# A change to a kernel

A Trainium2 kernel in raw Bass. Each change is traced through the code before it is run; then its result is given, and at the end why.

## The inputs

From the reference program:

~~~python
kernel_name = 'mk_xattn_ffn_d2_seqx_r4_1ad2f1'
~~~

The reference program's inputs, by name, type and shape:

~~~text
x: float32 [32, 256, 256]
ctx_768: float32 [32, 77, 192]
L0_xattn_Wq: float32 [256, 1024]
L0_xattn_Wk: float32 [192, 1024]
L0_xattn_Wv: float32 [192, 1024]
L0_xattn_Wo: float32 [1024, 256]
L0_xattn_bo: float32 [256]
L0_ffn_w_gate: int32 [768, 256]
L0_ffn_w_up: int32 [768, 256]
L0_ffn_w_down: int32 [256, 768]
L1_xattn_Wq: float32 [256, 1024]
L1_xattn_Wk: float32 [192, 1024]
L1_xattn_Wv: float32 [192, 1024]
L1_xattn_Wo: float32 [1024, 256]
L1_xattn_bo: float32 [256]
L1_ffn_rhs: float32 [256, 256]
~~~

## The kernel

This version passes the check below. Parts that the changes do not touch are left out, as marked.

~~~python
from contextlib import ExitStack
import numpy as np
import concourse.bass as bass
from concourse import mybir
ALU = mybir.AluOpType
ACT = mybir.ActivationFunctionType
F32 = mybir.dt.float32
F32R = mybir.dt.float32r
F16 = mybir.dt.float16
BF16 = mybir.dt.bfloat16
I32 = mybir.dt.int32
AX_X = mybir.AxisListType.X
P = 128
HEADS, DH = 16, 64
UNITS = 4
# ... lines 16 to 20 left out
def xattn_ffn_kernel(nc, x, ctx, wq0, wk0, wv0, wo0, bo0, w_gate, w_up, w_down,
                     wq1, wk1, wv1, wo1, bo1, rhs, out):
    B, NQ, D = x.shape
    NK, DC = ctx.shape[1], ctx.shape[2]
    INNER = HEADS * DH
    HID = w_gate.shape[0]
    QT = NQ // P
    KT = D // P
    MT = INNER // P
    HC = HID // P
# ... lines 31 to 36 left out
    NG = TOK // GRP
    SUB = [(0, P), (P, P), (2 * P, HG - 2 * P)]
    VR = (GRP + P - 1) // P
    SUBV = [(t * P, min(P, GRP - t * P)) for t in range(VR)]
# ... lines 41 to 43 left out
    W_UP = 64.0
# ... lines 45 to 49 left out
    with stack:
        def sb(name, shape, dt, where=stack):
            return where.enter_context(nc.sbuf_tensor(name, shape, dt))
        def sem(name):
            return stack.enter_context(nc.semaphore(name))
# ... lines 55 to 57 left out
        nrm_d = nc.dram_tensor("mid_n", (B, NQ, D), F32).ap()
# ... lines 59 to 62 left out
        wq_h = [sb(f"wq_h{l}", [P, KT, INNER], F16) for l in range(2)]
        wq_l = [sb(f"wq_l{l}", [P, KT, INNER], F16) for l in range(2)]
# ... lines 65 to 71 stand in the diff
        wdT = sb("wdT", [P, HC, D], F16)
        rhs_q = sb("rhs_q", [P, KT, D], F16)
        rhs_sb = sb("rhs_sb", [P, D], F32)
        x_pair = sb("x_pair", [P, 2, QT * D], F32)
        x_in, xn = (x_pair[:, i, :].rearrange("p (t d) -> p t d", d=D) for i in range(2))
        st1 = sb("st1", [P, QT, 6], F32)
        mv1 = sb("mv1", [P, QT, 2], F32)
        ve1 = sb("ve1", [P, QT], F32)
        rs1 = sb("rs1", [P, QT], F32)
        psum = stack.enter_context(nc.psum_tensor("psum", [P, 8, 512], F32))
# ... lines 82 to 91 left out
        OA = psum[:, 5, :].rearrange("p (t d) -> p t d", d=D)
# ... lines 93 to 135 left out
        s_pick, s_split = sem("s_pick"), sem("s_split")
# ... lines 137 to 173 left out
        s_kvf = sem("s_kvf")
        s_sk = [sem(f"s_sk{i}") for i in range(2)]
        s_sv = [sem(f"s_sv{t}") for t in range(VR)]
        HALVES = INNER // 512
        KVL = 2 * MT + VR * HALVES
        KVT = 2 * KVL
        RING = 4
        assert KVT % RING == 0
        LATE_AT = ((0, 0), (0, 1), (0, 2), (0, 3), (1, 1), (1, 3), (2, 0), (2, 1))
        LATE = len(LATE_AT)
        LATE_BASE = NG * KVT - LATE
        LATE_T = VR - LATE // HALVES
# ... lines 186 to 207 left out
        def after(eng, s, count):
            if not (isinstance(count, int) and count <= 0):
                eng.wait_ge(s, count)
# ... lines 211 to 248 left out
        def product(pe, o, w, x, halved, **flags):
            if not halved:
                return pe.matmul(o, w, x, **flags)
            for b in range(2):
                last = pe.matmul(o[b * DH:(b + 1) * DH], w[:, b * DH:(b + 1) * DH], x, **flags)
            return last
# ... lines 255 to 264 left out
        def high(act, dst, src, scale=1.0):
            return act.activation(dst, src, ACT.Copy, scale=scale)
# ... lines 267 to 274 left out
        def low(dve, dst, src, hi):
            return dve.tensor_tensor(dst, src, hi, ALU.subtract)
# ... lines 277 to 279 left out
        def normalise_rows(dve, k, dst, src, mv, rs, count, s_done):
            dve.wait_ge(s_inv[k], count)
            dve.sem_inc(s_stgo[k], 1)
            for t in range(QT):
                dve.tensor_scalar(dst[:, t, :], src[:, t, :], mv[:, t, 0:1], rs[:, t:t + 1], ALU.subtract,
                                  ALU.mult).then_inc(s_done, 1)
        def spreads(dve, src, st, s_done):
            for t in range(QT):
                dve.bn_stats(st[:, t, :], src[:, t, :]).then_inc(s_done, 1)
        def moments(dve, k, st, mv, ve, s_spread, s_done, b):
            dve.wait_ge(s_spread, QT * (b + 1))
            dve.sem_inc(s_stgo[k], 1)
            for t in range(QT):
                dve.bn_aggr(mv[:, t, :], st[:, t, :]).then_inc(s_done, 1)
            dve.wait_ge(s_done, QT * (b + 1))
            dve.tensor_scalar(ve[:, :], mv[:, :, 1], EPS, None, ALU.add).then_inc(s_var[k], 1)
# ... lines 296 to 298 left out
        def inverse(pool, k, ve, rs, count):
            pool.wait_ge(s_var[k], count)
            pool.tensor_tensor(rs[:, :], ve[:, :], half_neg[:, :], ALU.pow).then_inc(s_inv[k], 1)
        def shift(pool, k, mv, rs, count):
            pool.tensor_scalar(nmr[k][:, :], mv[:, :, 0], -1.0, None, ALU.mult).then_inc(s_neg[k], 1)
            pool.wait_ge(s_inv[k], count)
            pool.wait_ge(s_neg[k], count)
            pool.tensor_tensor(nmr[k][:, :], nmr[k][:, :], rs[:, :], ALU.mult).then_inc(s_nmr[k], 1)
# ... lines 307 to 313 left out
        with nc.Block() as block:
# ... lines 315 to 408 left out
            def _(pool):
# ... lines 410 to 459 left out
                pool.dma_start(rhs_raw[:, :].rearrange("p (t d) -> p t d", d=D),
                               rhs.rearrange("(t p) d -> p t d", p=P)).then_inc(s_rr, 16)
                def split_bias():
                    pool.memset(pick[:, :], 0.0).then_inc(s_pick, 1)
                    for r in range(3):
                        pool.wait_ge(s_pick, r + 1)
                        pool.memset(pick[r * 32:r * 32 + 1, :], 1.0).then_inc(s_pick, 1)
# ... lines 467 to 485 stand in the diff
                pool.tensor_tensor(ve1[:, :], mv1[:, :, 1], eps[:, :], ALU.add).then_inc(s_ve, 1)
                pool.wait_ge(s_ve, 1)
                pool.tensor_tensor(rs1[:, :], ve1[:, :], half_neg[:, :], ALU.pow).then_inc(s_rs, 1)
                inverse(pool, 0, ve1, rs1, 1)
                shift(pool, 0, mv1, rs1, 1)
            @block.scalar
            def _(act):
                def kv_high(j):
                    act.wait_ge(s_k[j], 16 * len(kv_items[j][0]))
                    act.activation(kv_items[j][1], kv_raw[j], ACT.Copy, scale=W_UP).then_inc(s_kh, 1)
# ... lines 496 to 774 left out
        x_res = sb("x_res", [P, QT, D], F32)
# ... lines 776 to 784 left out
        x1 = [sb(f"x1_{i}", [P, QT, D], F32) for i in range(2)]
        st2, st3 = (sb(f"st{i}", [P, QT, 6], F32) for i in (2, 3))
        mv2, mv3 = (sb(f"mv{i}", [P, QT, 2], F32) for i in (2, 3))
        rs2, rs3 = (sb(f"rs{i}", [P, QT], F32) for i in (2, 3))
        ve2, ve3 = (sb(f"ve{i}", [P, QT], F32) for i in (2, 3))
        yn = sb("yn", [P, QT, D], F32)
        x2 = sb("x2", [P, QT, D], F32)
        x216 = sb("x216", [P, QT, 2, D], F16)
# ... lines 793 to 802 left out
        q_a = sb("q_a", [P, QT, D], F32)
        q_i = sb("q_i", [P, QT, D], F16)
        qiT = sb("qiT", [P, KT, NQ], F16)
        ya = sb("ya", [P, QT, D], F32)
# ... lines 807 to 813 stand in the diff
        s_s, s_m, s_e, s_r = sem("s_s"), sem("s_m"), sem("s_e"), sem("s_r")
# ... lines 815 to 817 left out
        s_st2, s_mv2, s_x2 = sem("s_st2"), sem("s_mv2"), sem("s_x2")
        s_st3, s_mv3, s_yn = sem("s_st3"), sem("s_mv3"), sem("s_yn")
        s_x216h, s_x216l, s_x2d = sem("s_x216h"), sem("s_x216l"), sem("s_x2d")
        s_g, s_th, s_sg, s_hf, s_hh = sem("s_g"), sem("s_th"), sem("s_sg"), sem("s_hf"), sem("s_hh")
        s_hlp, s_hld = sem("s_hlp"), sem("s_hld")
# ... lines 823 to 844 left out
        LOW_DVE = (1, 4)
        LOW_POOL = tuple(c for c in range(HC) if c not in LOW_DVE)
        def uses(lay):
            out = []
            for u in range(UNITS):
# ... lines 850 to 874 stand in the diff
            if kind == "q":
                return s_ql, UNITS * h + k + 3
            if kind == "turned_x":
                return s_xl, 1 if isinstance(h, int) and h < 0 else h + 3 - B
# ... lines 879 to 885 stand in the diff
        kinds, place = {}, 1
# ... lines 887 to 915 left out
        with nc.Block() as block:
            @block.sync
            def _(sp):
# ... lines 919 to 922 left out
                def store_late_values(t):
                    t0, rows = SUBV[t]
# ... lines 925 to 935 left out
                def turn_second_rows(b):
                    sp.wait_ge(s_x216l, b + 1)
                    after(sp, s_g, HC * b)
                    sp.dma_start_transpose(x2T[:, :, :, :, :].rearrange("p t r k q -> p (t r k) q"),
                                           x216[:, :, :, :].rearrange("p t r d -> p (t r d)")).then_inc(s_x2d, 16)
# ... lines 941 to 950 left out
                def body(h, like, lay, plan, odd):
# ... lines 952 to 965 left out
                    for u in range(UNITS):
                        turning = lay[(u - 1) // UNITS] is not None
                        if u == 0 and lay[-1] is not None:
# ... lines 969 to 971 left out
                            sp.dma_start(x_res[:, :, :], batch_of(x_src[lay[-1]], b_res)).then_inc(s_xr, 16)
# ... lines 973 to 984 left out
                        if u == 1 and lay[0] is not None:
                            after(sp, s_pv, n - 2)
                            load_values(0, at_own, lay[0])
                        if u == 3 and lay[0] is not None:
                            after(sp, s_pv, n)
                            load_values(1, at_own, lay[0])
# ... lines 991 to 1000 stand in the diff
                            after(sp, s_xt, h + 3 - B)
# ... lines 1002 to 1019 left out
            def _(pe):
                def scores(k, u, k_need):
# ... lines 1022 to 1027 left out
                    for t in range(QT):
                        for a in range(PPU):
                            at = slice((t * PPU + a) * NK, (t * PPU + a + 1) * NK)
                            for q, (w, part) in enumerate(terms):
                                done = (t, a, q) == (QT - 1, PPU - 1, len(terms) - 1)
                                for b in range(2):
                                    rows = slice(b * DH, (b + 1) * DH)
# ... lines 1035 to 1039 left out
                def project(k, u, l):
                    pe.wait_ge(s_ol, k + 1)
                    for t in range(QT):
                        for a in range(PPU):
                            ts, m = slice(t * P, (t + 1) * P), u * PPU + a
                            for q, (oo, ww) in enumerate(((oT_h[u % 2], wo_h[l]), (oT_l[u % 2], wo_h[l]),
                                                          (oT_h[u % 2], wo_l[l]))):
                                first = u == 0 and t == 0 and a == 0 and q == 0
# ... lines 1048 to 1055 stand in the diff
                def weigh_values(k, u, v_need, p_need, o):
                    pe.wait_ge(s_vb[u // 2], v_need)
                    if o is OV:
                        after(pe, s_ol, k)
# ... lines 1060 to 1072 left out
                def gate_up(c, o):
                    for a, w in ((0, wgT), (1, wuT)):
                        oo = o[:, a, :].rearrange("p (t q) -> p t q", q=P)
                        terms = [(k, part) for k in range(KT) for part in range(2)]
                        for q, (k, part) in enumerate(terms):
                            last = product(pe, oo, w[:, k, c * P:(c + 1) * P], x2T[:, :, part, k, :], True,
                                           start=(q == 0), stop=(q == len(terms) - 1))
                    last.then_inc(s_g, 1)
                def down(t, o):
                    terms = [(c, hh) for c in range(HC) for hh in (hT_h, hT_l)]
                    for q, (c, hh) in enumerate(terms):
                        last = product(pe, o[:, 0, :], hh[:, c, t * P:(t + 1) * P], wdT[:, c, :], True, start=(q == 0),
                                       stop=(q == len(terms) - 1))
                    last.then_inc(s_d, 1)
# ... lines 1087 to 1091 left out
                def late_values(e):
                    if e >= 2:
                        pe.wait_ge(s_kvf, RING + LATE_BASE + e - 1)
                    t0, rows = SUBV[LATE_T + e // HALVES]
# ... lines 1096 to 1102 left out
                def body(h, like, lay, plan, odd):
                    n = UNITS * h
                    def bank(*use):
                        where, before = plan[use]
                        if before is not None:
                            pe.wait_ge(*released(before[0], h + before[1]))
                        return RG[where]
# ... lines 1110 to 1124 stand in the diff
                            if u == 2 and lay[1] == 1:
                                pe.wait_ge(s_xl, h + 3 - B)
                            queries(pe, (u + 2) % UNITS, lay[(u + 2) // UNITS], like + (u + 2) // UNITS, bank("q", u), True)
                        if u == 3 and lay[-2] == 1:
# ... lines 1129 to 1141 stand in the diff
                        if four is not None:
# ... lines 1143 to 1159 stand in the diff
                        if three is not None and (like, u) != (NB, 2):
                            weigh_values(n + u - 3, (u - 3) % UNITS, 16 * (h + (u - 3) // UNITS + 1),
# ... lines 1162 to 1167 left out
                pe.wait_ge(s_split, 7)
                bodies(pe, body, (1, 1))
            @block.scalar
            def _(act):
                def body(h, like, lay, plan, odd):
                    n = UNITS * h
                    def bank(*use):
                        return RG[plan[use][0]]
                    def tanh_gate(c, b):
                        k = HC * b + c
                        act.wait_ge(s_g, k + 1)
                        after(act, s_sg, k - 1)
                        act.activation(th[:, c % 2, :], bank("gu", c)[:, 0, :], ACT.Tanh,
                                       scale=G_SCALE).then_inc(s_th, 1)
                    def high_hidden(c, b):
                        act.wait_ge(s_hf, HC * b + c + 1)
                        if c == 0:
                            after(act, s_d, QT * b)
                        high(act, hT_h[:, c, :], hf[:, c % 2, :]).then_inc(s_hh, 1)
                    def high_probabilities(v, t):
# ... lines 1188 to 1190 left out
                        high(act, p16[v % 2][:, t, 0, :, 0:NK], pr[:, t, :, :]).then_inc(s_ph, 1)
                    def exponentials(k, i, t):
                        act.wait_ge(s_m, QT * k + t + 1)
                        after(act, s_p, QT * (k - 2) + t + 1)
                        for b in range(HPU):
                            last = act.activation(ex[i][:, t, b, :], SC[:, t, b * NK:(b + 1) * NK], ACT.Exp,
                                                  bias=nmax[i][:, t, b:b + 1], accum_out=den[i][:, t, b:b + 1])
# ... lines 1198 to 1210 stand in the diff
                        if (like, u) == (NB, 0):
# ... lines 1212 to 1215 left out
                        if late_tile(like, u) is not None:
                            e = late_tile(like, u)
                            if e % HALVES == 0:
                                act.wait_ge(s_sv[LATE_T + e // HALVES], 16 * 2 * (2 * NG - 1))
# ... lines 1220 to 1228 stand in the diff
                            high(act, qT_h[(u + 1) % 2][:, :, :], RG[(u + 1) % 2], Q_DOWN).then_inc(s_qh, 1)
                        if u == 2 and lay[-2] == 1 and like <= NB:
                            act.wait_ge(s_li, h - 1 - B)
                            after(act, s_qi, h - 2 - B)
# ... lines 1233 to 1272 stand in the diff
                def body(h, like, lay, plan, odd):
                    n = UNITS * h
                    def bank(*use):
                        return RG[plan[use][0]]
                    def sigmoid_gate(c, b):
                        dve.wait_ge(s_th, HC * b + c + 1)
                        dve.scalar_tensor_tensor(out=sg[:, c % 2, :], in0=th[:, c % 2, :], scalar=1.0,
                                                 in1=bank("gu", c)[:, 0, :], op0=ALU.add,
                                                 op1=ALU.mult).then_inc(s_sg, 1)
                    def hidden(c, b):
                        o = bank("gu", c)
                        dve.wait_ge(s_sg, HC * b + c + 1)
                        if c == 1:
                            after(dve, s_hlp, len(LOW_POOL) * b)
                        elif c >= 2 and c - 2 in LOW_POOL:
                            dve.wait_ge(s_hlp, len(LOW_POOL) * b + LOW_POOL.index(c - 2) + 1)
                        dve.scalar_tensor_tensor(out=hf[:, c % 2, :], in0=o[:, 1, :], scalar=HID_SCALE,
                                                 in1=sg[:, c % 2, :], op0=ALU.mult, op1=ALU.mult).then_inc(s_hf, 1)
                    def low_hidden(c, b):
                        dve.wait_ge(s_hh, HC * b + c + 1)
                        low(dve, hT_l[:, c, :], hf[:, c % 2, :], hT_h[:, c, :]).then_inc(s_hld, 1)
                    def out_rows(t):
# ... lines 1295 to 1297 left out
                        dve.scalar_tensor_tensor(out=y[:, t, :], in0=bank("down", t)[:, 0, :], scalar=FFN_SCALE,
                                                 in1=x1[odd][:, t, :], op0=ALU.mult,
                                                 op1=ALU.add).then_inc(s_yd, 1)
                    def quantising_scale(g):
                        dve.wait_ge(s_am, g + 1)
                        dve.tensor_scalar(lsc[:, :], am_n[:, :] if like == NB + 1 else am[:, :, 0], 1e-12, 1.0 / INT8_MAX, ALU.max,
                                          ALU.mult).then_inc(s_ls, 1)
# ... lines 1305 to 1310 left out
                    def reciprocals(k, i, t):
# ... lines 1312 to 1320 stand in the diff
                            low_rows(dve, h + 2)
                        if lay[(u - 1) // UNITS] is not None:
# ... lines 1323 to 1333 stand in the diff
                            dve.tensor_scalar(q_i[:, :, :], q_a[:, :, :], MAGIC + INT8_MAX, MAGIC,
# ... lines 1335 to 1340 stand in the diff
                            e = late_tile(like, u)
                            dve.wait_ge(s_kvh, LATE_BASE + e + 1)
# ... lines 1343 to 1352 stand in the diff
                        if u == 2 and lay[2] == 0:
                            moments(dve, 0, st1, mv1, ve1, s_st, s_mv, h + 2)
                        if u == 2 and lay[0] is not None and lay[-2] == 0:
                            reciprocals(n + u, u % 2, 0)
# ... lines 1357 to 1362 stand in the diff
                            moments(dve, 1, st2, mv2, ve2, s_st2, s_mv2, h - 2)
                        if u == 0 and like == NB + 1:
                            for t in range(QT):
                                dve.tensor_scalar(x2[:, t, :], x1[1 - odd][:, t, :], mv2[:, t, 0:1], None,
                                                  ALU.subtract).then_inc(s_x2, 1)
                            dve.wait_ge(s_x2, QT * (h - 1))
                            dve.tensor_reduce(am[:, :, 0], x2[:, :, :], AX_X, ALU.max,
# ... lines 1370 to 1372 left out
                            dve.tensor_tensor(am_n[:, :], am[:, :, 0], rs2[:, :], ALU.mult).then_inc(s_am, 1)
                            quantising_scale(h - 2 - B)
                            dve.wait_ge(s_li, h - 1 - B)
                            dve.tensor_tensor(step_n[:, :], linv[:, :], rs2[:, :], ALU.mult).then_inc(s_end, 1)
                            dve.wait_ge(s_end, 2)
                            for t in range(QT):
                                dve.tensor_scalar(q_a[:, t, :], x2[:, t, :], step_n[:, t:t + 1], MAGIC, ALU.mult,
# ... lines 1380 to 1398 stand in the diff
                                dve.scalar_tensor_tensor(out=ya[:, t, :], in0=bank("quant", t)[:, 0, :],
                                                         scalar=lsc[:, t:t + 1], in1=rhs_sb[:, :], op0=ALU.mult,
                                                         op1=ALU.mult).then_inc(s_ya, 1)
                        if u == 1 and lay[1] == 1:
                            dve.wait_ge(s_xh, h + 3 - B)
                            low(dve, turned_rows(like + 1, 1),
                                bank("turned_x", 0).rearrange("p k (t q) -> p t k q", q=P),
                                turned_rows(like + 1, 0)).then_inc(s_xl, 1)
                        if u == 1 and lay[-2] == 1 and like <= NB:
                            dve.wait_ge(s_x2, QT * (h - 1))
# ... lines 1409 to 1414 stand in the diff
                            dve.tensor_scalar(qiT[:, :, :], as_f16(bank("turned_q", 0)), -INT8_MAX, None,
# ... lines 1416 to 1432 stand in the diff
                            dve.tensor_tensor(yo[:, :, :], ya[:, :, :], x1[1 - odd][:, :, :], ALU.add).then_inc(s_ysum, 1)
# ... lines 1434 to 1446 stand in the diff
                            dve.scalar_tensor_tensor(out=x1[odd][:, :, :], in0=OA, scalar=O_DOWN, in1=x_res[:, :, :],
                                                     op0=ALU.mult, op1=ALU.add).then_inc(s_x1, 1)
                bodies(dve, body)
            @block.gpsimd
            def _(pool):
                def body(h, like, lay, plan, odd):
                    def low_hidden(c, b):
                        pool.wait_ge(s_hh, HC * b + c + 1)
                        pool.tensor_tensor(hT_l[:, c, :], hf[:, c % 2, :], hT_h[:, c, :],
                                           ALU.subtract).then_inc(s_hlp, 1)
                    def weights_of(b, v, t):
# ... lines 1458 to 1460 left out
                        after(pool, s_pl, QT * (k - 1) + t + 1)
                        r = rden[i][:, t, :].unsqueeze(2).to_broadcast([P, HPU, NK])
                        pool.tensor_tensor(pr[:, t, :, :], ex[i][:, t, :, :], r, ALU.mult).then_inc(s_p, 1)
                    def low_of(b, v, t):
                        d = p16[v % 2]
# ... lines 1466 to 1483 stand in the diff
                            weights_of(h - 1, 3, 1)
# ... lines 1485 to 1510 stand in the diff
_INS = ['x', 'ctx_768', 'L0_xattn_Wq', 'L0_xattn_Wk', 'L0_xattn_Wv', 'L0_xattn_Wo', 'L0_xattn_bo',
# ... lines 1512 to 1514 left out
def kernel(**inputs):
# ... lines 1516 to 1521 left out
    for name in _INS:
        a = _np.ascontiguousarray(inputs[name])
        arrays[f"in_{name}_dram"] = a
        args.append(nc.dram_tensor(f"in_{name}_dram", a.shape, _mybir.dt.from_np(a.dtype), kind="ExternalInput").ap())
    for i, (shape, dtype) in enumerate(_OUTS):
        dt = _mybir.dt.from_np(_np.dtype(dtype))
        args.append(nc.dram_tensor(f"out_{i}_dram", shape, dt, kind="ExternalOutput").ap())
# ... lines 1529 to 1531 left out
~~~

## The check

Each version is built for the chip and then run in the instruction-level simulator with its race detector on. The run must end, and the outputs must be finite and agree with the reference within bounds. A version can fail by a data race, a semaphore race, a deadlock, NaN or inf, wrong values, a read of memory that it has not written, or a refusal by the build. The simulator fills memory that was never written with NaN and refuses most reads of bytes that still belong to an earlier tile.

## Change 1, to the kernel above

~~~diff
--- before.py
+++ after.py
@@ -65,7 +65,7 @@
         wo_h = [sb(f"wo_h{l}", [P, MT, D], F16) for l in range(2)]
         wo_l = [sb(f"wo_l{l}", [P, MT, D], F16) for l in range(2)]
         bo_b = sb("bo_b", [P, 2, D], F32)
-        bo_rows = sb("bo_rows", [P, 2, D], BF16)
+        bo_rows = sb("bo_rows", [P, D], BF16)
         pick = sb("pick", [P, P], BF16)
         wgT = sb("wgT", [P, KT, HID], F16)
         wuT = sb("wuT", [P, KT, HID], F16)
@@ -467,19 +467,19 @@
                     mid, rest = slice(32, 64), slice(64, P)
                     pool.wait_ge(s_pick, 4)
                     pool.wait_ge(s_bo, 32)
-                    pool.tensor_scalar(bo_b[:, :, :], bo_b[:, :, :], W_UP, None, ALU.mult).then_inc(s_split, 1)
+                    pool.tensor_scalar(bo_b[:, 0, :], bo_b[:, 0, :], W_UP, None, ALU.mult).then_inc(s_split, 1)
                     pool.wait_ge(s_split, 1)
-                    pool.tensor_copy(bo_rows[:, :, :], bo_b[:, :, :]).then_inc(s_split, 1)
+                    pool.tensor_copy(bo_rows[:, :], bo_b[:, 0, :]).then_inc(s_split, 1)
                     pool.wait_ge(s_split, 2)
-                    pool.tensor_tensor(bo_b[:, :, :], bo_b[:, :, :], bo_rows[:, :, :], ALU.subtract).then_inc(s_split, 1)
+                    pool.tensor_tensor(bo_b[:, 0, :], bo_b[:, 0, :], bo_rows[:, :], ALU.subtract).then_inc(s_split, 1)
                     for done, rows in ((3, mid), (4, rest)):
                         pool.wait_ge(s_split, done)
-                        pool.tensor_copy(bo_rows[rows, :, :], bo_b[rows, :, :]).then_inc(s_split, 1)
+                        pool.tensor_copy(bo_rows[rows, :], bo_b[rows, 0, :]).then_inc(s_split, 1)
                     pool.wait_ge(s_split, 5)
-                    pool.tensor_tensor(bo_b[rest, :, :], bo_b[rest, :, :], bo_rows[rest, :, :],
+                    pool.tensor_tensor(bo_b[rest, 0, :], bo_b[rest, 0, :], bo_rows[rest, :],
                                        ALU.subtract).then_inc(s_split, 1)
                     pool.wait_ge(s_split, 6)
-                    pool.tensor_copy(bo_rows[rest, :, :], bo_b[rest, :, :]).then_inc(s_split, 1)
+                    pool.tensor_copy(bo_rows[rest, :], bo_b[rest, 0, :]).then_inc(s_split, 1)
                     pool.wait_ge(s_split, 7)
                 split_bias()
                 pool.wait_ge(s_mv, QT)
@@ -807,7 +807,7 @@
         y = sb("y", [P, QT, D], F32)
         yo = sb("yo", [P, QT, D], F32)
         s_vb = [sem(f"s_vb{g}") for g in range(2)]
-        s_xr, s_x1 = sem("s_xr"), sem("s_x1")
+        s_xr, s_xb, s_x1 = sem("s_xr"), sem("s_xb"), sem("s_x1")
         s_nl = sem("s_nl")
         s_end = sem("s_end")
         s_sgo = sem("s_sgo")
@@ -850,25 +850,21 @@
                 if lay[(u + 2) // UNITS] is not None:
                     out.append(("q", u))
                 if u == 0 and lay[-3] == 0:
-                    out += [("gu", 4), ("gu", 5)]
+                    out += [("gu", 2), ("gu", 3)]
                 if u == 1:
+                    if lay[-3] == 0:
+                        out += [("gu", 4), ("gu", 5)]
                     if lay[1] == 1:
                         out.append(("turned_x", 0))
                 if u == 2:
                     if lay[-3] == 0:
-                        out.append(("down", 0))
-                    if lay[-2] == 0:
-                        out.append(("gu", 0))
-                    if lay[-3] == 0:
-                        out.append(("down", 1))
-                    if lay[-2] == 0:
-                        out.append(("gu", 1))
+                        out += [("down", 0), ("down", 1)]
                     if lay[-2] == 1:
                         out.append(("turned_q", 0))
                 if u == 3 and lay[-2] == 1:
                     out += [("quant", 0), ("quant", 1)]
                 if u == 3 and lay[-2] == 0:
-                    out += [("gu", 2), ("gu", 3)]
+                    out += [("gu", 0), ("gu", 1)]
             return out
         def released(use, h):
             kind, k = use
@@ -879,7 +875,7 @@
             if kind == "turned_q":
                 return s_qe, h - 1 - B
             if kind == "gu":
-                return s_hf, HC * (h - 2 if k < 4 else h - 3) + k + 1
+                return s_hf, HC * (h - 2 if k < 2 else h - 3) + k + 1
             if kind == "down":
                 return s_yd, QT * (h - 3) + k + 1
             return s_ya, QT * (h - 2 - B) + k + 1
@@ -991,10 +987,10 @@
                         if u == 3 and lay[-3] == 0:
                             sp.wait_ge(s_yn, QT * (h - 2))
                             sp.dma_start(batch_of(n_rows, b_mid), yn[:, :, :]).then_inc(s_ys, 16)
-                        if u == 1 and lay[-2] == 0:
-                            turn_second_rows(h - 2)
                         if turning:
                             turn_probabilities(n + u - 1, (u - 1) % UNITS, 1)
+                        if u == 2 and lay[-2] == 0:
+                            turn_second_rows(h - 2)
                         if u == 2 and lay[2] == 1:
                             sp.wait_ge(s_ys, 16 * (h + 4 - B))
                             after(sp, s_x16l, B - 1 if h + 2 == B else 0)
@@ -1048,8 +1044,8 @@
                                 last = product(pe, OA[:, t, :], oo[:, a, ts], ww[:, m, :], l == 0 or u != 1,
                                                start=first, stop=(u == UNITS - 1 and a == PPU - 1 and q == 2),
                                                skip_group_check=True)
-                        if u == 1 - l:
-                            product(pe, OA[:, t, :], pick, bo_rows[:, l, :], True, start=False, stop=False,
+                        if u == 1 and l == 0:
+                            product(pe, OA[:, t, :], pick, bo_rows[:, :], True, start=False, stop=False,
                                     skip_group_check=True)
                     if u == UNITS - 1:
                         last.then_inc(s_oa, 1)
@@ -1110,15 +1106,16 @@
                     for u in range(UNITS):
                         three, four = lay[(u - 3) // UNITS], lay[-1]
                         if u == 0 and lay[-3] == 0:
+                            gate_up(2, bank("gu", 2))
+                        if u == 1 and lay[-3] == 0:
                             gate_up(4, bank("gu", 4))
                         if lay[0] is not None:
                             scores(n + u, u, 32 * (h + 1))
                         if u == 3 and lay[-2] == 0:
-                            gate_up(2, bank("gu", 2))
-                        if u == 2 and lay[-3] == 0:
-                            pe.wait_ge(s_hlp, len(LOW_POOL) * (h - 2))
-                            pe.wait_ge(s_hld, len(LOW_DVE) * (h - 2))
-                            down(0, bank("down", 0))
+                            pe.wait_ge(s_x2d, 16 * (h - 1))
+                            if like == 2:
+                                pe.wait_ge(s_kvf, RING + LATE_BASE + LATE - 1)
+                            gate_up(0, bank("gu", 0))
                         if ("q", u) in plan:
                             if u == 2 and lay[1] == 0:
                                 pe.wait_ge(s_xd, 16 * (h + 1))
@@ -1129,13 +1126,21 @@
                             pe.wait_ge(s_qe, h - 1 - B)
                             for t in range(QT):
                                 quantised(t, bank("quant", t))
+                        if u == 2 and lay[-3] == 0:
+                            pe.wait_ge(s_hlp, len(LOW_POOL) * (h - 2))
+                            pe.wait_ge(s_hld, len(LOW_DVE) * (h - 2))
+                            down(0, bank("down", 0))
                         if u == 0 and lay[-3] == 0:
+                            gate_up(3, bank("gu", 3))
+                        if u == 1 and lay[-3] == 0:
                             gate_up(5, bank("gu", 5))
                         if u == 1 and lay[1] == 1:
                             pe.wait_ge(s_nl, 16 * (h + 2 - B))
                             turn(pe, bank("turned_x", 0), xn).then_inc(s_xt, 1)
                         if u == 3 and lay[-2] == 0:
-                            gate_up(3, bank("gu", 3))
+                            if like == 2:
+                                pe.wait_ge(s_kvf, RING + LATE_BASE + LATE)
+                            gate_up(1, bank("gu", 1))
                         if (like, u) == (NB, 2):
                             weigh_values(n + u - 3, (u - 3) % UNITS, 16 * (h + (u - 3) // UNITS + 1),
                                          32 * (h + (u - 3) // UNITS + 1), OV_END)
@@ -1143,17 +1148,8 @@
                             if u == 0:
                                 after(pe, s_x1, h - 1)
                             project(n + u - 4, u, four)
-                        if u == 2 and lay[-2] == 0:
-                            pe.wait_ge(s_x2d, 16 * (h - 1))
-                            if like == 2:
-                                pe.wait_ge(s_kvf, RING + LATE_BASE + LATE - 1)
-                            gate_up(0, bank("gu", 0))
                         if u == 2 and lay[-3] == 0:
                             down(1, bank("down", 1))
-                        if u == 2 and lay[-2] == 0:
-                            if like == 2:
-                                pe.wait_ge(s_kvf, RING + LATE_BASE + LATE)
-                            gate_up(1, bank("gu", 1))
                         if u == 2 and lay[-2] == 1:
                             pe.wait_ge(s_qi, h - 1 - B)
                             turn(pe, as_f16(bank("turned_q", 0)), q_i).then_inc(s_qt, 1)
@@ -1198,13 +1194,13 @@
                         last.then_inc(s_e, 1)
                     for u in range(UNITS):
                         if u == 0 and lay[-3] == 0:
-                            high_hidden(3, h - 3)
+                            high_hidden(0, h - 3)
+                        if u == 1 and lay[-3] == 0:
+                            high_hidden(2, h - 3)
+                        if u == 2 and lay[-3] == 0:
+                            high_hidden(5, h - 3)
                         if u == 3 and lay[2] == 0:
                             cast_rows(act, h + 2)
-                        if u == 3 and lay[-2] == 0:
-                            high_hidden(0, h - 2)
-                        if u == 3 and lay[-2] == 0:
-                            high_hidden(1, h - 2)
                         if lay[-1] is not None:
                             act.wait_ge(s_pv, n + u - 3)
                             high(act, oT_h[u % 2][:, :, :], weighed(like, u)).then_inc(s_oh, 1)
@@ -1220,9 +1216,9 @@
                             act.wait_ge(s_kv, LATE_BASE + e + 1)
                             high(act, late_place(0, e), late_bank(e), O_DOWN).then_inc(s_kvh, 1)
                         if u == 0 and lay[-3] == 0:
+                            tanh_gate(2, h - 3)
+                        if u == 1 and lay[-3] == 0:
                             tanh_gate(4, h - 3)
-                        if u == 1 and lay[-3] == 0:
-                            high_hidden(4, h - 3)
                         if lay[(u + 1) // UNITS] is not None:
                             act.wait_ge(s_q, n + u + 2)
                             after(act, s_s, QT * (n + u))
@@ -1233,40 +1229,38 @@
                             for t in range(QT):
                                 act.activation(q_a[:, t, :], x2[:, t, :], ACT.Copy, scale=linv[:, t:t + 1],
                                                bias=MAGIC).then_inc(s_qa, 1)
-                        if u == 1 and lay[-3] == 0:
-                            tanh_gate(5, h - 3)
                         if lay[0] is not None:
                             exponentials(n + u, u % 2, 0)
+                        if u == 0 and lay[-3] == 0:
+                            high_hidden(1, h - 3)
+                            tanh_gate(3, h - 3)
+                        if u == 1 and lay[-3] == 0:
+                            high_hidden(3, h - 3)
+                            tanh_gate(5, h - 3)
                         if u == 1 and lay[1] == 1:
                             act.wait_ge(s_xt, h + 3 - B)
                             high(act, turned_rows(like + 1, 0),
                                  bank("turned_x", 0).rearrange("p k (t q) -> p t k q", q=P)).then_inc(s_xh, 1)
                         if u == 3 and lay[-2] == 0:
-                            tanh_gate(2, h - 2)
+                            tanh_gate(0, h - 2)
                         if u == 3 and lay[-3] == 0:
                             act.wait_ge(s_nmr[2], h - 2)
                             act.wait_ge(s_ys, 16 * (h - 2))
                             normalise(act, yn, y, rs3, 2, s_yn)
                         if u == 3 and lay[-2] == 0:
-                            tanh_gate(3, h - 2)
-                        if u == 1 and lay[-2] == 0:
-                            act.wait_ge(s_x2, QT * (h - 1))
-                            after(act, s_x2d, 16 * (h - 2))
-                            high(act, x216[:, :, 0, :], x2[:, :, :]).then_inc(s_x216h, 1)
+                            tanh_gate(1, h - 2)
                         if lay[0] is not None:
                             exponentials(n + u, u % 2, 1)
-                        if u == 2 and lay[-2] == 0:
-                            tanh_gate(0, h - 2)
                         if u == 2 and lay[2] == 0:
                             act.wait_ge(s_nmr[0], h + 2)
                             act.wait_ge(s_x16l, h + 1)
                             normalise(act, xn, x_in, rs1, 0, s_xn)
                         if u == 1 and lay[-3] == 0:
-                            high_hidden(5, h - 3)
-                        if u == 2 and lay[-2] == 0:
-                            tanh_gate(1, h - 2)
-                        if u == 3 and lay[-2] == 0:
-                            high_hidden(2, h - 2)
+                            high_hidden(4, h - 3)
+                        if u == 1 and lay[-2] == 0:
+                            act.wait_ge(s_x2, QT * (h - 1))
+                            after(act, s_x2d, 16 * (h - 2))
+                            high(act, x216[:, :, 0, :], x2[:, :, :]).then_inc(s_x216h, 1)
                 bodies(act, body, (1, 2))
             @block.vector
             def _(dve):
@@ -1312,9 +1306,6 @@
                         dve.wait_ge(s_e, QT * k + t + 1)
                         dve.reciprocal(rden[i][:, t, :], den[i][:, t, :]).then_inc(s_r, 1)
                     for u in range(UNITS):
-                        if u == 0 and lay[-2] == 0:
-                            dve.wait_ge(s_x1, h - 1)
-                            spreads(dve, x1[1 - odd], st2, s_st2)
                         if u == 3 and lay[-3] == 0:
                             moments(dve, 2, st3, mv3, ve3, s_st3, s_mv3, h - 3)
                         if u == 3 and lay[2] == 0:
@@ -1323,11 +1314,11 @@
                             reciprocals(n + u - 1, (u - 1) % 2, 1)
                         if lay[0] is not None:
                             maxima(n + u, u % 2, 0)
-                        if u == 0 and lay[-2] == 0:
-                            moments(dve, 1, st2, mv2, ve2, s_st2, s_mv2, h - 2)
                         if lay[-1] is not None:
                             dve.wait_ge(s_oh, n + u - 3)
                             low(dve, oT_l[u % 2][:, :, :], weighed(like, u), oT_h[u % 2][:, :, :]).then_inc(s_ol, 1)
+                        if u == 2 and lay[-3] == 0:
+                            low_hidden(4, h - 3)
                         if u == 2 and lay[-2] == 1:
                             dve.wait_ge(s_qa, QT * (h - 1 - B))
                             after(dve, s_qt, h - 2 - B)
@@ -1335,6 +1326,15 @@
                                               ALU.min, ALU.subtract).then_inc(s_qi, 1)
                         if lay[0] is not None:
                             maxima(n + u, u % 2, 1)
+                        if u == 0 and lay[-3] == 0:
+                            sigmoid_gate(2, h - 3)
+                            hidden(2, h - 3)
+                        if u == 1 and lay[-3] == 0:
+                            sigmoid_gate(4, h - 3)
+                            hidden(4, h - 3)
+                        if u == 2 and lay[-2] == 0:
+                            dve.wait_ge(s_x216h, h - 1)
+                            low(dve, x216[:, :, 1, :], x2[:, :, :], x216[:, :, 0, :]).then_inc(s_x216l, 1)
                         if u == 1 and lay[-2] == 1 and like <= NB:
                             normalise_rows(dve, 1, x2, x1[1 - odd], mv2, rs2, h - 1, s_x2)
                         if late_tile(like, u) is not None:
@@ -1343,10 +1343,6 @@
                             dve.scalar_tensor_tensor(out=late_place(1, e), in0=late_bank(e), scalar=O_DOWN,
                                                      in1=late_place(0, e), op0=ALU.mult,
                                                      op1=ALU.subtract).then_inc(s_kvf, 1)
-                        if u == 3 and lay[-2] == 0:
-                            low_hidden(1, h - 2)
-                        if u == 0 and lay[-3] == 0:
-                            sigmoid_gate(4, h - 3)
                         if u == 2 and lay[2] == 0:
                             dve.wait_ge(s_x, 16 * (h + 3))
                             spreads(dve, x_in, st1, s_st)
@@ -1357,6 +1353,21 @@
                         if lay[(u + 1) // UNITS] is not None:
                             dve.wait_ge(s_qh, n + u + 2)
                             low_q(dve, (u + 1) % 2, RG[(u + 1) % 2]).then_inc(s_ql, 1)
+                        if u == 0 and lay[-3] == 0:
+                            low_hidden(1, h - 3)
+                        if u == 0 and lay[-2] == 0:
+                            dve.wait_ge(s_x1, h - 1)
+                            spreads(dve, x1[1 - odd], st2, s_st2)
+                        if u == 0 and lay[-2] == 0:
+                            moments(dve, 1, st2, mv2, ve2, s_st2, s_mv2, h - 2)
+                        if u == 0 and lay[-3] == 0:
+                            sigmoid_gate(3, h - 3)
+                            hidden(3, h - 3)
+                        if u == 1 and lay[-2] == 0:
+                            normalise_rows(dve, 1, x2, x1[1 - odd], mv2, rs2, h - 1, s_x2)
+                        if u == 1 and lay[-3] == 0:
+                            sigmoid_gate(5, h - 3)
+                            hidden(5, h - 3)
                         if u == 0 and lay[-2] == 1:
                             dve.wait_ge(s_x1, h - 1)
                             spreads(dve, x1[1 - odd], st2, s_st2)
@@ -1380,19 +1391,6 @@
                                                   ALU.add).then_inc(s_qa, 1)
                         if u == 2 and lay[-3] == 0:
                             out_rows(0)
-                        if u == 2 and lay[-2] == 0:
-                            sigmoid_gate(0, h - 2)
-                        if u == 2 and lay[-2] == 0:
-                            hidden(0, h - 2)
-                        if u == 1 and lay[-3] == 0:
-                            low_hidden(4, h - 3)
-                        if u == 1 and lay[-2] == 0:
-                            dve.wait_ge(s_x216h, h - 1)
-                            low(dve, x216[:, :, 1, :], x2[:, :, :], x216[:, :, 0, :]).then_inc(s_x216l, 1)
-                        if u == 1 and lay[-3] == 0:
-                            sigmoid_gate(5, h - 3)
-                        if u == 1 and lay[-3] == 0:
-                            hidden(5, h - 3)
                         if u == 3 and lay[-2] == 1:
                             for t in range(QT):
                                 dve.wait_ge(s_a1, QT * (h - 2 - B) + t + 1)
@@ -1409,6 +1407,10 @@
                             dve.tensor_reduce(am[:, :, 0], x2[:, :, :], AX_X, ALU.max,
                                               apply_absolute_value=True).then_inc(s_am, 1)
                             quantising_scale(h - 2 - B)
+                        if u == 2 and lay[-1] == 1:
+                            dve.wait_ge(s_xr, 16 * h)
+                            bias = bo_b[:, 1, :].unsqueeze(1).to_broadcast([P, QT, D])
+                            dve.tensor_tensor(x_res[:, :, :], x_res[:, :, :], bias, ALU.add).then_inc(s_xb, 1)
                         if u == 2 and lay[-2] == 1:
                             dve.wait_ge(s_qt, h - 1 - B)
                             after(dve, s_a1, QT * (h - 2 - B))
@@ -1416,17 +1418,13 @@
                                               ALU.max).then_inc(s_qe, 1)
                         if u == 2 and lay[-3] == 0:
                             out_rows(1)
-                        if u == 0 and lay[-3] == 0:
-                            hidden(4, h - 3)
                         if u == 3 and lay[-2] == 0:
-                            sigmoid_gate(2, h - 2)
-                            hidden(2, h - 2)
-                            sigmoid_gate(3, h - 2)
-                            hidden(3, h - 2)
+                            sigmoid_gate(0, h - 2)
+                            hidden(0, h - 2)
+                            sigmoid_gate(1, h - 2)
+                            hidden(1, h - 2)
                         if lay[0] is not None and not (u == 2 and lay[-2] == 0):
                             reciprocals(n + u, u % 2, 0)
-                        if u == 0 and lay[-2] == 0:
-                            normalise_rows(dve, 1, x2, x1[1 - odd], mv2, rs2, h - 1, s_x2)
                         if u == 3 and lay[-2] == 1:
                             dve.wait_ge(s_ya, QT * (h - 1 - B))
                             after(dve, s_yo, 16 * (h - 2 - B))
@@ -1434,13 +1432,12 @@
                         if u == 2 and lay[-3] == 0:
                             dve.wait_ge(s_yd, QT * (h - 2))
                             spreads(dve, y, st3, s_st3)
-                        if u == 2 and lay[-2] == 0:
-                            sigmoid_gate(1, h - 2)
-                        if u == 2 and lay[-2] == 0:
-                            hidden(1, h - 2)
                         if u == 3 and lay[-1] is not None:
                             dve.wait_ge(s_oa, h)
-                            dve.wait_ge(s_xr, 16 * h)
+                            if lay[-1] == 0:
+                                dve.wait_ge(s_xr, 16 * h)
+                            else:
+                                dve.wait_ge(s_xb, h - B)
                             after(dve, s_x2, QT * (h - 1))
                             if lay[-2] == 1:
                                 dve.wait_ge(s_ysum, h - 1 - B)
@@ -1466,18 +1463,20 @@
                         pool.wait_ge(s_ph, QT * (UNITS * b + v) + t + 1)
                         pool.tensor_tensor(d[:, t, 1, :, 0:NK], pr[:, t, :, :], d[:, t, 0, :, 0:NK],
                                            ALU.subtract).then_inc(s_pl, 1)
-                    def probabilities(b, v, t, between=None):
+                    def probabilities(b, v, t):
                         k = UNITS * b + v
                         weights_of(b, v, t)
                         pool.wait_ge(s_p, QT * k + t + 1)
                         after(pool, s_pt[(v - 2) % UNITS], 32 * (b + v // 2))
                         pool.tensor_copy(p16[v % 2][:, t, 0, :, 0:NK], pr[:, t, :, :]).then_inc(s_ph, 1)
-                        if between is not None:
-                            low_hidden(*between)
                         low_of(b, v, t)
                     for u in range(UNITS):
                         if u == 0 and lay[-3] == 0:
+                            low_hidden(0, h - 3)
+                        if u == 1 and lay[-3] == 0:
                             low_hidden(2, h - 3)
+                        if u == 2 and lay[-3] == 0:
+                            low_hidden(5, h - 3)
                         if (like, u) == (NB - 1, 3):
                             weights_of(h, 2, 1)
                         elif (like, u) == (NB, 0):
@@ -1485,26 +1484,23 @@
                             low_of(h - 1, 3, 0)
                             low_of(h - 1, 3, 1)
                         elif lay[(u - 1) // UNITS] is not None:
-                            probabilities(h + (u - 1) // UNITS, (u - 1) % UNITS, 1,
-                                          (5, h - 3) if u == 1 and lay[-3] == 0 else None)
-                        elif u == 1 and lay[-3] == 0:
-                            low_hidden(5, h - 3)
-                        if u == 0 and lay[-3] == 0:
+                            probabilities(h + (u - 1) // UNITS, (u - 1) % UNITS, 1)
+                        if u == 1 and lay[-3] == 0:
                             low_hidden(3, h - 3)
+                        if u == 2 and lay[2] == 0:
+                            inverse(pool, 0, ve1, rs1, h + 2)
+                            shift(pool, 0, mv1, rs1, h + 2)
                         if (like, u) == (NB - 1, 3):
                             weights_of(h, 3, 0)
                             low_of(h, 2, 1)
                         elif lay[0] is not None:
                             probabilities(h, u, 0)
-                        if u == 1 and lay[2] == 0:
-                            inverse(pool, 0, ve1, rs1, h + 2)
-                            shift(pool, 0, mv1, rs1, h + 2)
+                        if u == 0 and (lay[-2] == 0 or lay[-3] == 0):
+                            inverse(pool, 1, ve2, rs2, h - 1)
                         if u == 2 and lay[-3] == 0:
                             inverse(pool, 2, ve3, rs3, h - 2)
                             shift(pool, 2, mv3, rs3, h - 2)
-                        if u == 2 and lay[-2] == 0:
-                            low_hidden(0, h - 2)
-                        if u == 3 and lay[-1] is not None:
+                        if u == 3 and lay[-1] == 1 and lay[-2] == 1:
                             inverse(pool, 1, ve2, rs2, h)
                 for h in range(NB + 2):
                     body(h, h, *kinds[h], h % 2)
~~~

### Trace

1. Hunks in order.
- `bo_rows` becomes `[P, D]`. `split_bias` touches only `bo_b[:, 0, :]`, still with seven `s_split` increments.
- `s_xb` is a new semaphore.
- `uses`: `gu` 2,3 at u0, 4,5 at u1, `down` 0,1 at u2, `gu` 0,1 at u3. `released`: split at `k < 2`.
- SP: `turn_second_rows` moves from u1 to u2, after `turn_probabilities`.
- PE: the bias product runs only for l == 0; `gate_up` and `down` are re-placed.
- ACT: tanh, `high_hidden` and the `x216` cast are re-placed.
- DVE: sigmoid, hidden, `low_hidden`, `x216` low and LayerNorm 2 are re-placed; a new add into `x_res` appears.
- Pool: `low_hidden` re-placed; `inverse(0)`/`shift(0)` move to u2; `inverse(1)` is split over two conditions.

2. Layer-0 bias. The ops use `bo_rows[rows, :]` with rows 32..63 and 64..127: legal starts, two operands of matching shape. The increments are scale, copy, subtract, mid copy, rest copy, rest subtract and rest copy: seven, meeting `pe.wait_ge(s_split, 7)`. `product(pe, OA[:, t, :], pick, bo_rows[:, :], ...)` at u == 1 is the old position for l = 0, after the u == 0 start product.

3. Layer-1 bias. Is it lost or scaled wrongly? `bo_b[:, 1, :]` is no longer multiplied by `W_UP`; it is added to `x_res`, which enters as `OA * O_DOWN + x_res`. An unscaled bias is the right operand there. The old full-partition Pool reads imply that all 128 rows of `bo_b` are loaded.

4. Is the new read of `bo_b` ordered behind its DMA? DVE does not wait on `s_bo`. Pool does (`pool.wait_ge(s_bo, 32)`) before its later `inverse` increments `s_inv`, and DVE waits on `s_inv` in `normalise_rows` of layer 0, well before the first `lay[-1] == 1`. That chain orders it. Pool's writes are to index 0, disjoint bytes.

5. `x_res`. The load is issued at SP u0; DVE waits `s_xr >= 16*h` at u2, adds, increments `s_xb`; at u3 `dve.wait_ge(s_xb, h - B)`. First trip h = B+1: value 1, one add done. Last h = NB: value B, B adds done. Body NB+1 has no `lay[-1]`. The removed `s_xr` wait for layer 1 is covered by the earlier one. The waits guarding the next load are in lines left out, but the last reader, the x1 update, is unchanged.

6. `inverse(1)` counts. For h = 2..B+1 `lay[-2] == 0` gives counts 1..B at u0. At h = B+2 `lay[-3] == 0` gives B+1. The u3 form needs both `lay[-1]` and `lay[-2]` equal to 1, so h = B+2..NB with counts B+2..NB. At h = 3..B+1 both halves of the `or` hold but it is one call. No count is skipped or repeated. DVE at h = B+2, u1 waits `s_inv >= B+1`, which Pool issued at u0.

7. Can Pool u0 block DVE? Pool's `inverse(pool, 1, ...)` waits `s_var[1] >= h-1`, from DVE `moments` at u0. Before that DVE needs `hidden(2)`, which waits `s_hlp >= 4b+1`; Pool issues `low_hidden(0)` first in u0. Pool's `probabilities(h, 0, 0)` needs DVE `reciprocals` late in u0, which depends on nothing after it on Pool. No cycle is found here.

8. Hidden pipeline, batch b = h-3. ACT orders `high_hidden` 0,1 (u0), 2,3,4 (u1), 5 (u2), so `s_hh` rises as c+1. Pool's order is 0,2,3,5, matching `LOW_POOL.index`. DVE does 1 at u0 and 4 at u2.
- `hidden(3)` overwrites `hf[1]` after `low_hidden(1)` on DVE.
- `hidden(4)` waits `4b+2`, Pool's `low_hidden(2)` at the start of u1.
- `hidden(5)` waits `4b+3`, `low_hidden(3)`; that needs ACT `high_hidden(3)`, after `exponentials(n+u, ., 0)`, whose maxima precede on DVE.
- `hidden(0)` of the next batch is at u3, after `low_hidden(4)` at u2, whose `s_hh` wait also covers ACT's read. `hidden(1)` waits `4b`, including `low_hidden(5)`.

9. `th` and `hT`. `tanh_gate(2)` needs `s_sg >= 6b+1`, reached at u3 of the body before. `high_hidden(0)` keeps `after(act, s_d, QT * b)`, so `hT_h` is not overwritten before the preceding `down`; every low write follows an `s_hh`. `down(0)` waits `4(h-2)` and `2(h-2)`: all six chunks of batch h-3. Pool 5 and DVE 4 at u2 run ahead of anything needing `down`.

10. PSUM releases. `gu` 0,1 in body h belong to batch h-2, the others to h-3: `HC * (h - 2 if k < 2 else h - 3) + k + 1` agrees. The non-q order in `uses` (2,3; 4,5,turned_x; down 0,1,turned_q; at u3 quant 0,1 or `gu` 0,1) equals PE's issue order. Is q listed before `gu` 2 while PE issues `gu` 2 first? The old list had the same inversion with `gu` 4; the bank choice stands in lines left out and is not settled here. In ACT and DVE the first `gu` of u0 and u1 precedes the query cast and the second follows it.

11. LayerNorm 2 to `x216`. DVE normalises x2 at u1; ACT waits `s_x2 >= QT*(h-1)` and `s_x2d >= 16*(h-2)` at the end of u1; DVE writes the low half at u2 after `s_x216h >= h-1`; SP waits `s_x216l >= h-1` and `s_g >= 6(h-2)`, which `gate_up(5)` of u1 completes; PE waits `s_x2d >= 16*(h-1)` at u3. For h = 2 the `s_g` count is 0. `gate_up(1)` needs no second `s_x2d` wait, since PE met it. ACT's read of x2 is over before DVE overwrites x2 next body, because DVE met `s_x216h` before.

12. `like == 2`: the `s_kvf` waits now sit at u3, after the last late tile (2,1). Pool's `inverse(0)` at u2 waits DVE `moments(0)` of u2, which needs `s_x216h` from ACT u1 and no later Pool work. `reciprocals` for u2 then releases `probabilities(h, 2, 0)`.

13. Weighing. No fault is found in printed lines. The riskiest new access is the read and in-place update of `x_res` with `bo_b[:, 1, :]`; `dve.wait_ge(s_xr, 16 * h)` and `dve.wait_ge(s_xb, h - B)` close it. The remaining risk is a cycle through the unseen bank plan. The forecast is a pass.

Verdict before the run: it passes the check (chance of passing: 77 in 100).

### Result

The version passed the check. It also gave the right result on a Trainium2 chip.

## Why change 1 passed

A near version deadlocked:

~~~text
DeadlockException: Deadlock detected!
simulate(): machine quiescent with 6 timeline(s) still parked — deadlock:
  The program has branches, so an instruction said to be still to come may never run.
  Core 0: PL is stuck at I-23242 (TensorTensor, kernel.py:301): s_var1 (Sem180) is 64 and must be >= 65. Everything found on this core that adds to it has run; DVE I-18372 (TensorScalarPtr, kernel.py:295) is the last in program order.
  Core 0: PE is stuck at I-23251 (EventSemaphore, just after kernel.py:253): barrier_Pool_Activation_PE_DVE_SP_release (Sem97) is 0 and must be >= 1. PL I-23258 (EventSemaphore) would add 4, but comes 4 instructions after I-23242, where PL is stuck.
[cut]
~~~

From that version to this one (the hunks that bear on the fault; 6 others are left out):

~~~diff
--- before.py
+++ after.py
@@ -1494,5 +1501,5 @@
                             inverse(pool, 2, ve3, rs3, h - 2)
                             shift(pool, 2, mv3, rs3, h - 2)
-                        if u == 3 and lay[-2] == 1:
+                        if u == 3 and lay[-1] == 1 and lay[-2] == 1:
                             inverse(pool, 1, ve2, rs2, h)
                 for h in range(NB + 2):
~~~

The place that could most easily break is Pool's `inverse(pool, 1, ve2, rs2, h)`, whose guard the change rewrote. `for h in range(NB + 2)` runs a last body h = NB + 1. There `lay[-2] == 1` holds, but no batch is projected, so `lay[-1]` is None. `if u == 3 and lay[-1] == 1 and lay[-2] == 1` stops the call at h = NB.

The near version had only `u == 3 and lay[-2] == 1`. Its last body called `inverse` once more with count h. The message shows this: Pool stuck on `s_var1` at 64, needing 65, with every DVE increment already run. So NB + 1 = 65 and NB = 64. Pool then never reaches the closing barrier, where PE is parked. The original guard, `lay[-1] is not None`, gave the same protection.

The printed counts now meet exactly. The u0 form gives 1..B for h = 2..B+1 and B+1 at h = B+2; the u3 form gives B+2..NB. The rule comes from code and message: a wait's count must not exceed the increments the program makes.

The six other hunks between the versions are left out above as not bearing on the fault, so what they change cannot be read here. That the version holding them is correct is shown by the passing run.

The trace in hindsight. The forecast was right. Step 6 decided it: "h = B+2..NB with counts B+2..NB" leaves out body NB+1, the call on which the near version hung. Recounted, the counts are 1 to 64 once each.



Step 3 inferred from old reads that all rows of `bo_b` are loaded, and took the unscaled bias as right although `O_DOWN` is not printed. Step 5 left the guard of the next `x_res` load to lines left out, and step 10 left the bank choice open. The pass settles these for the simulator, and the chip result was right too. Step 13 named `x_res` as the riskiest access; the near run points to the `inverse` guard instead.

To carry over. When a guard on a waiting call in a software-pipelined loop is rewritten, list the counts it asks for in the drain bodies and compare the largest with the total increments the producer makes.
